# A change to a kernel

A Trainium2 kernel in raw Bass for eight cores. Each change is traced through the code before it is run; then its result is given, and at the end why.

## The inputs

From the reference program:

~~~python
kernel_name = 'mk_xattn_ffn_d4_seqx_r8_1b7636'
~~~

The reference program's inputs, by name, type and shape, before any split over the cores:

~~~text
x: float32 [8, 128, 128]
ctx_1024: float32 [8, 128, 128]
L0_xattn_in_proj_w: float32 [384, 128]
L0_xattn_in_proj_b: float32 [384]
L0_xattn_out_w: float32 [128, 128]
L0_xattn_out_b: float32 [128]
L0_ffn_ln_gamma: float32 [128]
L0_ffn_ln_beta: float32 [128]
L0_ffn_abel_w: float32 [128, 128]
L0_ffn_abel_b: float32 [128]
L0_ffn_moe_gate_w: float32 [128, 8]
L0_ffn_moe_gate_b: float32 [8]
L0_ffn_ew1: float32 [8, 128, 256]
L0_ffn_eb1: float32 [8, 256]
L0_ffn_ew2: float32 [8, 256, 128]
L0_ffn_eb2: float32 [8, 128]
L0_ffn_gens: float32 [3, 128, 128]
L0_ffn_gc_w: float32 [256, 1]
L0_ffn_gc_b: float32 [1]
L1_xattn_Wq: float32 [128, 128]
L1_xattn_bq: float32 [128]
L1_xattn_Wk: float32 [128, 128]
L1_xattn_bk: float32 [128]
L1_xattn_Wv: float32 [128, 128]
L1_xattn_bv: float32 [128]
L1_xattn_Wo: float32 [128, 128]
L1_xattn_bo: float32 [128]
L1_xattn_w1: float32 [64, 3]
L1_xattn_b1: float32 [64]
L1_xattn_w2: float32 [64, 64]
L1_xattn_b2: float32 [64]
L1_xattn_w3: float32 [1, 64]
L1_xattn_b3: float32 [1]
L1_ffn_w1: float32 [8, 512, 128]
L1_ffn_w2: float32 [8, 128, 256]
L1_ffn_router_w: float32 [8, 128]
L2_xattn_Wq: float32 [128, 128]
L2_xattn_Wk: float32 [128, 128]
L2_xattn_Wv: float32 [128, 128]
L2_xattn_Wo: float32 [128, 128]
L2_ffn_w_gate: float32 [512, 128]
L2_ffn_w_up: float32 [512, 128]
L2_ffn_w_down: float32 [128, 512]
L3_xattn_Wq: float32 [128, 512]
L3_xattn_Wkv: float32 [128, 1024]
L3_xattn_null_kv: float32 [2, 64]
L3_xattn_ln_q_g: float32 [512]
L3_xattn_ln_q_b: float32 [512]
L3_xattn_ln_out_g: float32 [512]
L3_xattn_ln_out_b: float32 [512]
L3_xattn_Wout: float32 [512, 128]
L3_ffn_gate_w: float32 [128, 8]
L3_ffn_gate_b: float32 [8]
L3_ffn_w1: float32 [8, 128, 512]
L3_ffn_b1: float32 [8, 512]
L3_ffn_w2: float32 [8, 512, 128]
L3_ffn_b2: float32 [8, 128]
~~~

## The kernel

This version passes the check below. Parts that the changes do not touch are left out, as marked.

~~~python
import concourse.bass as bass
from concourse import mybir
from contextlib import ExitStack
CORES = 8
T, D = 128, 128
NH, HD = 16, 8
GR, HG = 4, 4
E = 8
EPS = 1e-5
NEG = -1.0e30
LOG_T_MIN, LOG_T_MAX = -2.302585092994046, 2.302585092994046
LN2 = 0.6931471805599453
LOG_SCALE = -1.5 * LN2
MAGIC = 1.5 * 2.0 ** 23
LH, LD = 8, 64
INNER = LH * LD
BLOCKS = INNER // 128
SQUARINGS = 4
ROOT = 177.0 ** 0.5
X3 = 2.0 / 3.0
X1, X2 = X3 * (1 + ROOT) / 88, X3 * (1 + ROOT) / 352
X4, X5 = (-271 + 29 * ROOT) / (315 * X3), 11 * (-1 + ROOT) / (1260 * X3)
X6, X7 = 11 * (-9 + ROOT) / (5040 * X3), (89 - ROOT) / (5040 * X3 ** 2)
Y2 = (857 - 58 * ROOT) / 630
CONST_COLS = dict(ident=128, iota8=8, mask4=4, ind16=16, causal_q=128, causal_k=128)
PARAM_COLS = dict(
    l0_wq=128, l0_wk=128, l0_wv=128, l0_bq=1, l0_bk=1, l0_bv=1,
    l0_wo=128, ln_gamma=1, ln_beta=1, abel_w=128, l0_gate=8, l0_gate_b=8, l0_b2=128, gc_a=128, gc_m=128, gc_b=1,
# ... lines 29 to 33 left out
LOADS = [("l0_wq", "l0_bv"), ("l0_wo", "gc_b"), ("l1_wq", "l1_gate"), ("l2_wq", "null_v"), ("l2_wg", "l2_wd"),
         ("l3_wq", "l3_b2")]
ROW_COLS = dict(l0_bo=128, l1_bo=128, abel_b=128)
MOE_W = [(256, 256, 2), (512, 256, 0), (512, 512, 4)]
EXPERTS_PER_LOAD = 2
def places(cols):
    at, out = 0, {}
    for name, width in cols.items():
        out[name] = (at, width)
        at += width
    return out, at
CONST_AT, CONST_N = places(CONST_COLS)
PARAM_AT, PARAM_N = places(PARAM_COLS)
ROW_AT, ROW_N = places(ROW_COLS)
def build(nc, x_in, ctx_in, gens_in, consts_in, params_in, rows_in, moe0_in, moe1_in, moe2_in, out):
    fp32, bf16, u32 = mybir.dt.float32, mybir.dt.bfloat16, mybir.dt.uint32
    ALU, ACT, AX = mybir.AluOpType, mybir.ActivationFunctionType, mybir.AxisListType
    moe_in = [moe0_in, moe1_in, moe2_in]
    HG_SCALE = HD ** -0.5
    ctx = ExitStack()
    with ctx:
        def sb(name, shape, dt=fp32):
            return ctx.enter_context(nc.sbuf_tensor(name, shape, dt))
        def sem(name):
            return ctx.enter_context(nc.semaphore(name))
# ... lines 59 to 67 left out
        def experts_of(tile, m):
            return tile[:].rearrange("p (e n) -> p e n", n=sum(MOE_W[m]))
        def expert(m, e):
            if m == 2 and e >= E // 2:
                return experts_of(moe0, 2)[:, e - E // 2]
            return experts_of([moe0, moe1, moe2][m], m)[:, e]
# ... lines 74 to 77 left out
        def const(name):
            at, n = CONST_AT[name]
            return consts[:, at:at + n]
        def par(name, lo=0, n=None):
            at, width = PARAM_AT[name]
            return params[:, at + lo:at + (width if n is None else lo + n)]
        def row(name, lo=0, n=None):
            at, width = ROW_AT[name]
            return rows[:, at + lo:at + (width if n is None else lo + n)]
        ident = const("ident")
        identb = sb("identb", [128, 128], bf16)
        causq = sb("causq", [128, T], bf16)
        causk = sb("causk", [128, T], bf16)
        ones = sb("ones", [128, 128])
        log_gain = sb("log_gain", [128, 1])
        bn = sb("bn", [T, 6])
        mv = sb("mv", [T, 8, 2])
        veps = sb("veps", [T, 9])
        rstd = sb("rstd", [T, 9])
        neghalf = sb("neghalf", [128, 1])
        xn = sb("xn", [T, 8, D])
        xnT = sb("xnT", [D, 8, T])
        kT = sb("kT", [D, 3, T])
        V = sb("V", [T, 3, D])
# ... lines 102 to 105 left out
        TILE = 32
# ... lines 107 to 113 left out
        oT = sb("oT", [D, 3, T])
        F = sb("F", [128, 3, NH])
# ... lines 116 to 134 left out
        RING = 4
# ... lines 136 to 178 left out
        bank = [ctx.enter_context(nc.psum_tensor(f"bank{i}", [128, 512], fp32)) for i in range(8)]
# ... lines 180 to 182 left out
        params_loaded = [sem(f"params_loaded{i}") for i in range(len(LOADS))]
        moe_loaded = [[sem(f"moe{m}_loaded{i}") for i in range(E // EXPERTS_PER_LOAD)] for m in range(3)]
        ones_made, vz_made, caus_made, bd_made, ident_made, gamma_made, gwo_made = [sem(n) for n in (
            "ones_made", "vz_made", "caus_made", "bd_made", "ident_made", "gamma_made", "gwo_made")]
        dchain, pchain = sem("dchain"), sem("pchain")
        x_ready, mv_ready, xn_ready, xnT_ps, xnT_ready = [sem(n) for n in (
            "x_ready", "mv_ready", "xn_ready", "xnT_ps", "xnT_ready")]
        kv_ps, k_ready, km_ready, v_ready = [sem(n) for n in ("kv_ps", "k_ready", "km_ready", "v_ready")]
        q_ps, q_ready, s_ps, max_ready, st_ps, exp_ready, av_done, oT_ready, out_ps = [
            sem(n) for n in ("q_ps", "q_ready", "s_ps", "max_ready", "st_ps", "exp_ready", "av_done",
                             "oT_ready", "out_ps")]
        vz_ready, tanh_gate = sem("vz_ready"), sem("tanh_gate")
        negF_ready, w1_made, stat_ready, stat_half, feat_ready, mlp_ps, mlp_ready, logt_ready, tinv_ready, ein_ready = [sem(n) for n in (
            "negF_ready", "w1_made", "stat_ready", "stat_half", "feat_ready", "mlp_ps", "mlp_ready", "logt_ready", "tinv_ready", "ein_ready")]
        gen_ps, gen2_ready, lift_ready, mid_ready, pw_ready, sq_ps, sq_ready = [sem(n) for n in (
            "gen_ps", "gen2_ready", "lift_ready", "mid_ready", "pw_ready", "sq_ps", "sq_ready")]
        turn_ready = sem("turn_ready")
        high_summed, low_summed = sem("high_summed"), sem("low_summed")
        head_exp_ready, rstd_ps, rstd_row_ready, q_scaled = [sem(n) for n in (
            "head_exp_ready", "rstd_ps", "rstd_row_ready", "q_scaled")]
        centred_ready, late_ready = sem("centred_ready"), sem("late_ready")
        wgt_ready, wT_ps, wT_ready, bias_ps = [sem(n) for n in ("wgt_ready", "wT_ps", "wT_ready", "bias_ps")]
# ... lines 205 to 222 left out
        HALVES = [slice(0, INNER // 2), slice(INNER // 2, INNER)]
        HEAD_HALVES = [slice(0, LH // 2), slice(LH // 2, LH)]
        QET_BANKS, O3_BANKS, O3T_BANKS = [1, 0], [2, 4], [3, 1]
        SCALED = 2.0 ** -SQUARINGS
        FOURTH = X2 * SCALED ** 4
        idt6 = ident.unsqueeze(1).broadcast_to([128, 6, 128])
        def flat(a):
            return a.rearrange("p a g n -> p (a g) n")
        TURN = {0: 1, 1: 2, 2: 3, 3: 4, 4: 5, 6: 6, 7: 7}
        CHUNKS = [w2 // 128 for _, w2, _ in MOE_W]
        S_BANKS = [[0, 1, 2, 5], [0, 1, 2, 3], [0, 1, 2, 3]]
        UP_RING = [[0, 1], [0, 1, 5, 3], [0, 1, 2, 3]]
        DOWN_BANKS = [[2, 3, 2, 3, 2, 3, 2, 7], [6, 7, 2], [6, 7]]
        up_at = lambda m, e: bank[UP_RING[m][e % len(UP_RING[m])]]
        down_at = lambda m, e: bank[DOWN_BANKS[m][e % len(DOWN_BANKS[m])]][:, 0:D]
        AV_BANKS = [2, 2, 1]
        values_at, sums_at = [lambda K, i=i: bank[AV_BANKS[K]][:, T * i:T * (i + 1)] for i in range(2)]
        OUT_BANKS = [3, 5, 5]
        out_of = lambda K: bank[OUT_BANKS[K]][:, 0:D]
        ST_BANKS = [[3, 4, 0, 1], [7, 5, 4, 0], [6, 7, 5, 4]]
        RSTD_BANKS = {2: 0, 3: 6, 4: 5, 7: 6}
        RSTD_ROWS = {2: 1, 3: 2, 4: 3, 7: 4}
        LAG = [2, 3, 2]
        LATE = 6
        @block.sync
        def _(sp):
            def load_params(n):
                first, last = LOADS[n]
                lo, hi = PARAM_AT[first][0], sum(PARAM_AT[last])
                sp.dma_start(params[:, lo:hi], params_in[:, lo:hi]).then_inc(params_loaded[n], 16)
            def load_experts(m):
                for i in range(E // EXPERTS_PER_LOAD):
                    e = slice(EXPERTS_PER_LOAD * i, EXPERTS_PER_LOAD * (i + 1))
                    place, to = experts_of([moe0, moe1, moe2][m], m), e
                    if m == 2 and i >= E // EXPERTS_PER_LOAD // 2:
                        sp.wait_ge(down_ps[0], E)
                        place, to = experts_of(moe0, 2), slice(e.start - E // 2, e.stop - E // 2)
                    sp.dma_start(place[:, to, :], moe_in[m][:, e, :]).then_inc(moe_loaded[m][i], 16)
# ... lines 261 to 280 left out
        def _(pool):
            steps = [0]
            def link(ins):
                steps[0] += 1
                ins.then_inc(pchain, 1)
                pool.wait_ge(pchain, steps[0])
            def deviation(n):
                pool.wait_ge(veps_ready, n + 1 if n < 6 else n)
                nc.gpsimd.tensor_tensor(rstd[:, n:n + 1], veps[:, n:n + 1], neghalf[:], ALU.pow).then_inc(rstd_ready, 1)
            def deviation3(k):
                pool.wait_ge(ve3_ready, k + 1)
                nc.gpsimd.tensor_tensor(rs3[:, k:k + 1], ve3[:, k:k + 1], neghalf[:], ALU.pow).then_inc(rs3_ready, 1)
# ... lines 293 to 299 left out
            def value_columns(K):
                pool.wait_ge(v_ready, K + 1)
                if K:
                    pool.wait_ge(av_done, K)
                nc.gpsimd.tensor_copy(head_columns[:, :, :, 0:HD], V[:, K].rearrange("p (r s d) -> p r s d", r=GR, s=HG)).then_inc(vz_ready, 1)
            def head_keys(K):
                pool.wait_ge(k_ready, K + 1)
                pool.wait_ge(st_ps, GR * K)
                in_group(Km[:], kT[:, K]).then_inc(km_ready, 1)
            def in_group(dst, src):
                return nc.gpsimd.tensor_tensor(dst.rearrange("p (s t) -> p s t", s=HG), src.unsqueeze(1).broadcast_to([D, HG, T]),
                                               const("mask4").unsqueeze(2).broadcast_to([D, HG, T]), ALU.mult)
            def weight_quant(k):
                w = par(("l2_wg", "l2_wu", "l2_wd")[k])
                link(nc.gpsimd.tensor_scalar(wr[:, 0], w, wsc[:, 1, k:k + 1], MAGIC, ALU.mult, ALU.add))
                link(nc.gpsimd.tensor_scalar(wr[:, 1], wr[:, 0], MAGIC, 1.0, ALU.subtract, ALU.min))
                nc.gpsimd.tensor_scalar(wq[:, k, :], wr[:, 1], -1.0, None, ALU.max).then_inc(wq_ready, 1)
                pool.wait_ge(wq_ready, k + 1)
# ... lines 318 to 331 left out
            nc.gpsimd.tensor_tensor(flat(pw), flat(scaled), flat(pw), ALU.add).then_inc(low_summed, 1)
            pool.wait_ge(params_loaded[1], 16)
            nc.gpsimd.tensor_scalar(gammac[:], par("ln_gamma"), (1.0 + EPS) ** -0.5, None, ALU.mult).then_inc(gamma_made, 1)
            deviation(1)
# ... lines 336 to 348 left out
            head_keys(1)
            pool.wait_ge(params_loaded[2], 16)
            for a, gain in enumerate((1.0 / (T * T), -1.0 / T, 1.0 / ((T - 1) * T))):
                nc.gpsimd.tensor_scalar(w1f[:, a], par("t_w1", 64 * a, 64), gain, None, ALU.mult).then_inc(w1_made, 1)
# ... lines 353 to 368 left out
            weight_quant(2)
            pool.wait_ge(params_loaded[5], 16)
            nc.gpsimd.tensor_tensor(gwo, par("l3_wo").rearrange("p (j d) -> p j d", j=BLOCKS),
                                    par("lno_g").unsqueeze(2).broadcast_to([128, BLOCKS, D]), ALU.mult).then_inc(gwo_made, 1)
# ... lines 373 to 376 left out
        def _(act):
            copy = lambda dst, src: nc.scalar.activation(dst, src, ACT.Copy)
            def norm_turned(n):
                act.wait_ge(xnT_ps, TURN[n])
                src = bank[4][:, xnT_at]
                if n in (3, 7):
                    copy(rstd_row[:], src).then_inc(centred_ready, 1)
                else:
                    copy(xnT[:, n], src).then_inc(xnT_ready, 1)
            def keys_values(K, ps):
                act.wait_ge(kv_ps, K + 1)
                if K == 0:
                    act.wait_ge(params_loaded[0], 16)
                if K == 1:
                    act.wait_ge(params_loaded[2], 16)
                if K == 2:
                    copy(kT[:, K], bank[ps][:, 0:128]).then_inc(k_ready, 1)
                elif K == 1:
                    nc.scalar.activation(kT[:, K], bank[ps][:, 0:128], ACT.Identity, bias=par(f"l{K}_bk"),
                                         accum_out=ksum[:]).then_inc(k_ready, 1)
                else:
                    nc.scalar.activation(kT[:, K], bank[ps][:, 0:128], ACT.Identity, bias=par(f"l{K}_bk")).then_inc(k_ready, 1)
                if K:
                    values_copied(K, ps)
            def values_copied(K, ps):
                copy(V[:, K], bank[ps][:, 128:256]).then_inc(v_ready, 1)
            def attention(K):
                if K != 1:
# ... lines 405 to 408 left out
                if K:
                    act.wait_ge(rstd_ps, RSTD_ROWS[2 * K])
                    copy(rstd_row[:], bank[RSTD_BANKS[2 * K]][:, 0:T]).then_inc(rstd_row_ready, 1)
                else:
                    act.wait_ge(q_ps, 1)
                if K == 1:
# ... lines 415 to 427 left out
                                                        ACT.Exp, bias=negF[:, h:h + 1],
                                                        accum_out=zsum[:, 0, h:h + 1])
                        last.then_inc(stat_ready, 1)
                    act.preload_act_table(ACT.Gelu)
                    for k in range(2):
                        act.wait_ge(mlp_ps, k + 1)
                        nc.scalar.activation(tmlp[:, k, :], bank[2][0:64, NH * k:NH * (k + 1)], ACT.Gelu,
                                             bias=par(f"t_b{k + 1}")[0:64]).then_inc(mlp_ready, 1)
                    act.preload_act_table(ACT.Exp)
                    act.wait_ge(logt_ready, 1)
                    act.wait_ge(ones_made, 2)
                    act.wait_ge(st_ps, 2 * GR)
                    nc.scalar.activation(tinv[:], logt[:], ACT.Exp, scale=-1.0, bias=log_gain[:]).then_inc(tinv_ready, 1)
                    act.wait_ge(tinv_ready, 1)
                    for h in range(HG):
                        nc.scalar.activation(Ex[:, T * h:T * (h + 1)], bank[ST_BANKS[1][0]][:, T * h:T * (h + 1)], ACT.Exp,
                                             scale=tinv[:, h:h + 1]).then_inc(head_exp_ready, 1)
                    for r in range(1, GR):
                        cols = slice(HG * T * r, HG * T * (r + 1))
# ... lines 447 to 449 left out
                else:
                    if K == 0:
                        nc.scalar.activation(qT[:, 0], src, ACT.Identity, bias=par("l0_bq")).then_inc(q_ready, 1)
                        values_copied(0, 3)
                        for a in range(2):
                            act.wait_ge(gen_ps, a + 1)
                            copy(gen2[:, a], bank[6 + a][:, 0:384].rearrange("p (g n) -> p g n", g=3)).then_inc(gen2_ready, 1)
                    for r in range(GR):
                        act.wait_ge(st_ps, GR * K + r + 1)
                        if K and r == 0:
                            act.wait_ge(av_done, K)
                        nc.scalar.activation(Ex[:, HG * T * r:HG * T * (r + 1)], bank[ST_BANKS[K][r]][:], ACT.Exp,
                                             scale=HG_SCALE).then_inc(exp_ready, 1)
                    if K == 0:
                        act.preload_act_table(ACT.Gelu)
            def squared_half(k, a):
                act.wait_ge(sq_ps, 2 * k + a + 1)
                return copy(pws[(k + 1) % 2][:, a], bank[6 + a][:, 0:384].rearrange("p (g n) -> p g n", g=3))
            def linear_keys():
                act.wait_ge(kmax_ready, 3)
                for j in range(BLOCKS):
                    nc.scalar.activation(EkT[:, j], bank[6][:, T * j:T * (j + 1)], ACT.Exp, bias=km[:, 1, j:j + 1],
                                         accum_out=km[:, 2, j:j + 1])
                nc.scalar.activation(km[:, 3], km[:, 0], ACT.Exp).then_inc(ekT_ready, 1)
            def experts(m):
                if m:
                    norm_turned([1, 3, 7][m])
                def router():
                    act.wait_ge(gap_ready, m + 1)
                    if m == 1:
                        nc.scalar.activation(pr[:], lg[:, 1], ACT.Exp, bias=sm[:, 1, 0:1],
                                             accum_out=sm[:, 1, 1:2]).then_inc(gap_done, 1)
                    else:
                        nc.scalar.activation(sm[:, m, 1:2], sm[:, m, 0:1], ACT.Tanh, scale=0.5).then_inc(gap_done, 1)
# ... lines 484 to 487 left out
                for e in range(E):
                    if m != 1 and e == 3:
                        act.wait_ge(wT_ps, 1 if m == 0 else 2)
                        if m == 0:
                            copy(late_wgt[:], bank[4][:, 0:2 * T])
                        copy(wT[:], bank[4][0:E, oT_at]).then_inc(wT_ready, 1)
                    src = up_at(m, e)
                    act.wait_ge(up_ps[m], e + 1)
# ... lines 496 to 511 left out
                    if m == 1 and 2 <= e < 5:
                        act.wait_ge(params_loaded[4], 16)
                        nc.scalar.activation([qs, qe, o3][e - 2], par(("l2_wg", "l2_wu", "l2_wd")[e - 2]), ACT.Abs,
                                             accum_out=wabs[:, e - 2:e - 1]).then_inc(wabs_ready, 1)
                if m == 0:
                    act.wait_ge(yT_ps, 1)
                    copy(yT[:], bank[4][:, xnT_at]).then_inc(yT_ready, 1)
                    act.wait_ge(gz_ready, 2)
                    nc.scalar.activation(gz[:, 3:4], gz[:, 2:3], ACT.Tanh).then_inc(tanh_ready, 1)
                    act.preload_act_table(ACT.Exp)
            def bit_ffn():
                act.preload_act_table(ACT.Silu)
                act.wait_ge(gu_ps, 1)
                act.wait_ge(asc_ready, 1)
                for c in HALVES:
                    nc.scalar.activation(hgate[:, c], bank[0][:, c], ACT.Silu, scale=asc[:, 4:5]).then_inc(gate_ready, 1)
                act.preload_act_table(ACT.Exp)
            def linear_attention():
                norm_turned(6)
                act.wait_ge(lno_ps, 1)
                copy(lno, bank[6][:, 0:256].rearrange("p (k n) -> p k n", k=2)).then_inc(lno_ready, 1)
                for i, c in enumerate(HALVES):
                    act.wait_ge(qs_ready, i + 1)
                    nc.scalar.activation(qe[:, c], qs[:, c], ACT.Exp).then_inc(qe_ready, 1)
                for i, c in enumerate(HALVES):
                    act.wait_ge(qeT_ps, i + 1)
                    copy(qeT.rearrange("p j t -> p (j t)")[:, c], bank[QET_BANKS[i]][:, c]).then_inc(qeT_ready, 1)
                for i, c in enumerate(HALVES):
                    act.wait_ge(o3T_ps, i + 1)
                    copy(o3T.rearrange("p j t -> p (j t)")[:, c], bank[O3T_BANKS[i]][:, c]).then_inc(o3T_ready, 1)
                act.preload_act_table(ACT.Gelu)
            act.preload_act_table(ACT.Exp)
# ... lines 544 to 548 left out
            act.wait_ge(v3_ps, 1)
            copy(V3, bank[7][:]).then_inc(v3_ready, 1)
            attention(1)
            experts(1)
# ... lines 553 to 557 left out
        def _(dve):
            steps = [0]
            def link(ins):
                steps[0] += 1
                ins.then_inc(dchain, 1)
                dve.wait_ge(dchain, steps[0])
            def signal(ins):
                steps[0] += 1
                ins.then_inc(dchain, 1)
                return steps[0]
# ... lines 568 to 595 left out
            def series_fourth():
                dve.wait_ge(gens_loaded, 16)
                dve.wait_ge(gen2_ready, 2)
                nc.vector.scalar_tensor_tensor(flat(lift), flat(gen), X1 / (X2 * SCALED), flat(gen2), ALU.mult,
                                               ALU.add).then_inc(lift_ready, 1)
            def halves(ps):
                return [(a, bank[ps + a][:, 0:384].rearrange("p (g n) -> p g n", g=3)) for a in range(2)]
            def series_eighth():
                dve.wait_ge(gen_ps, 3)
                dve.wait_ge(high_summed, 1)
                for a, fourth in halves(6):
                    nc.vector.scalar_tensor_tensor(mid[:, a], gen2[:, a], X3 * SCALED ** 2 / FOURTH, fourth, ALU.mult, ALU.add)
                    last = nc.vector.scalar_tensor_tensor(high[:, a], fourth, X7 / X4 * FOURTH, high[:, a], ALU.mult, ALU.add)
                last.then_inc(mid_ready, 1)
            def series_sum(a):
                dve.wait_ge(gen_ps, 4 + a)
                dve.wait_ge(low_summed, 1)
                nc.vector.scalar_tensor_tensor(pw[:, a], bank[6 + a][:, 0:384].rearrange("p (g n) -> p g n", g=3), X4 * FOURTH,
                                               pw[:, a], ALU.mult, ALU.add).then_inc(pw_ready, 1)
# ... lines 615 to 627 left out
            def rotation_step(k):
                dve.wait_ge(sq_ps, 2 * SQUARINGS + k)
                nc.vector.tensor_copy([rot23, rot][k][:, 0:D], bank[6][:, 0:128]).then_inc(sq_ready, 1)
                if k == 1:
                    dve.wait_ge(sq_ready, SQUARINGS + 2)
                    nc.vector.scalar_tensor_tensor(gjunk[:, 1], rot[:, 0:D], 1.0, par("gc_m"), ALU.mult, ALU.mult,
                                                   accum_out=rot[:, D:D + 1]).then_inc(sq_ready, 1)
            def attention(K):
                layer_norm(2 * K)
                if K == 0:
                    dve.wait_ge(consts_loaded, 16)
                    nc.vector.tensor_copy(identb[:], ident).then_inc(ident_made, 1)
                    masked_keys()
                if K:
                    if K == 1:
                        dve.wait_ge(xnT_ps, TURN[2])
                        nc.vector.tensor_copy(xnT[:, 2], bank[4][:, xnT_at]).then_inc(xnT_ready, 1)
                        linear_key_maxima()
                    dve.wait_ge(rstd_row_ready, K)
                    dve.wait_ge(q_ps, K + 1)
                    if K == 1:
                        nc.vector.scalar_tensor_tensor(qscaled[:], bank[4][:, q_at], HG_SCALE, rstd_row[:], ALU.mult,
# ... lines 650 to 655 left out
                else:
                    for r in range(GR):
                        dve.wait_ge(s_ps, GR * K + r + 1)
                        nc.vector.tensor_reduce(negmb[:, K // 2, HG * r:HG * (r + 1)],
                                                bank[S_BANKS[K][r]][:].rearrange("p (s t) -> p s t", s=HG), AX.X, ALU.max,
# ... lines 661 to 666 left out
                link(nc.vector.reciprocal(rinv[:], sums_at(K)))
                nc.vector.tensor_tensor(oT[:, K], values_at(K), rinv[:], ALU.mult).then_inc(oT_ready, 1)
                if K == 0:
                    series_sum(0)
                dve.wait_ge(out_ps, K + 1)
            def residual(K):
                sums[0] += 1
                nc.vector.tensor_copy(x[:], out_of(K)).then_inc(x_ready, 1)
            def link_x(ins):
                sums[0] += 1
                ins.then_inc(x_ready, 1)
                dve.wait_ge(x_ready, sums[0])
            sums = [0]
            def masked_keys():
                dve.wait_ge(params_loaded[0], 16)
                dve.wait_ge(k_ready, 1)
                nc.vector.tensor_tensor(Km[:].rearrange("p (s t) -> p s t", s=HG), kT[:, 0].unsqueeze(1).broadcast_to([D, HG, T]),
                                        mask, ALU.mult).then_inc(km_ready, 1)
            def statistics():
                def squares(first, end):
                    dve.wait_ge(stat_half, 1) if end == NH - 2 else dve.wait_ge(stat_ready, (end - 1) // HG + 1)
                    for h in range(first, end):
                        e = Ein[:, T * h:T * (h + 1)]
                        last = nc.vector.scalar_tensor_tensor(Ex[:, T * h:T * (h + 1)], e, 1.0, e, ALU.mult, ALU.mult,
                                                              accum_out=zsum[:, 1, h:h + 1])
                    return last
# ... lines 693 to 695 left out
                def maxima(r):
                    dve.wait_ge(s_ps, GR + r + 1)
                    nc.vector.tensor_reduce(negF[:, HG * r:HG * (r + 1)], bank[S_BANKS[1][r]][:].rearrange("p (s t) -> p s t", t=T),
                                            AX.X, ALU.max, negate=True).then_inc(negF_ready, 1)
# ... lines 700 to 706 left out
                squares(NH - HG, NH - 2)
                dve.wait_ge(stat_ready, GR)
                inverse = signal(nc.vector.reciprocal(zrec[:, 0], zsum[:, 0]))
                squares(NH - 2, NH - 1)
# ... lines 711 to 721 left out
                for r in range(1, GR):
                    dve.wait_ge(st_ps, GR + r + 1)
                    nc.vector.tensor_tensor(Ein[:, HG * T * r:HG * T * (r + 1)].rearrange("p (s t) -> p s t", s=HG),
                                            bank[ST_BANKS[1][r]][:].rearrange("p (s t) -> p s t", s=HG),
# ... lines 726 to 728 left out
            def linear_key_maxima():
                dve.wait_ge(kT3_ps, 1)
                dve.wait_ge(params_loaded[3], 16)
                nc.vector.tensor_reduce(km[:, 0], bank[6][:].rearrange("p (j t) -> p j t", j=BLOCKS), AX.X,
                                        ALU.max).then_inc(kmax_ready, 1)
            def linear_key_shift():
                dve.wait_ge(kmax_ready, 1)
                link(nc.vector.tensor_tensor(km[:, 0], km[:, 0], par("null_k"), ALU.max))
                nc.vector.tensor_scalar(km[:, 1], km[:, 0], -1.0, None, ALU.mult).then_inc(kmax_ready, 1)
                dve.wait_ge(kmax_ready, 2)
                nc.vector.tensor_tensor(km[:, 0], par("null_k"), km[:, 1], ALU.add).then_inc(kmax_ready, 1)
            def linear_sums():
                dve.wait_ge(ekT_ready, 1)
                link(nc.vector.tensor_tensor(km[:, 2], km[:, 2], km[:, 3], ALU.add))
                link(nc.vector.reciprocal(km[:, 4], km[:, 2]))
                nc.vector.tensor_scalar(km[:, 4], km[:, 4], 8.0, None, ALU.mult).then_inc(null_ready, 1)
# ... lines 745 to 830 left out
            def gated_first(t):
                src = up_at(1, t)
                dve.wait_ge(tanh_gate, t + 1)
                if t >= RING:
                    dve.wait_ge(down_ps[1], t - RING + 1)
                gates[t] = signal(nc.vector.scalar_tensor_tensor(hg[:, t % RING], hg[:, t % RING], 1.0, src[:, 0:256], ALU.add,
                                                                 ALU.mult))
            def gated(t):
                dve.wait_ge(dchain, gates[t])
                nc.vector.tensor_tensor(hs[:, t % RING, 0:256], up_at(1, t)[:, 256:512], hg[:, t % RING], ALU.mult)\
                    .then_inc(h_ready[1], 1)
            gates = {}
            def gate_scores(m):
                dve.wait_ge(lg_ps, m + 1)
                src = bank[4][:, lg_at]
                s = sm[:, m]
                if m == 1:
                    link(nc.vector.tensor_copy(lg[:, 1], src))
                    nc.vector.tensor_reduce(s[:, 0:1], lg[:, 1], AX.X, ALU.max, negate=True).then_inc(gap_ready, 1)
                else:
                    link(nc.vector.tensor_tensor(lg[:, m], src, par("l0_gate_b" if m == 0 else "l3_gate_b"), ALU.add))
                    link(nc.vector.max(mx[:, m], lg[:, m]))
                    nc.vector.tensor_tensor(s[:, 0:1], mx[:, m, 1:2], mx[:, m, 0:1], ALU.subtract).then_inc(gap_ready, 1)
            def top_softmax(m, first, second):
                weights, inverse, total = lg[:, m], sm[:, m, 2:3], sm[:, m, 1:2]
                dve.wait_ge(gap_done, m + 1)
                inverted = signal(nc.vector.reciprocal(inverse, total))
                first()
                dve.wait_ge(dchain, inverted)
                halved = signal(nc.vector.tensor_scalar(weights, pr[:], inverse, 0.5, ALU.mult, ALU.mult))
                second()
                dve.wait_ge(dchain, halved)
                link(nc.vector.max(mx[:, m], weights))
# ... lines 864 to 883 left out
            def wgt_step(ins, m):
                ins.then_inc(wgt_ready, 1)
                dve.wait_ge(wgt_ready, m + 1)
            def weight_scales():
                dve.wait_ge(wtot_ps, 1)
                link(nc.vector.tensor_scalar(wsc[:, 0], bank[4][:, 0:3], 1.0 / (D * 512), 1e-5, ALU.mult, ALU.max))
                nc.vector.reciprocal(wsc[:, 1], wsc[:, 0]).then_inc(wsc_ready, 1)
            def quant_scales(sc, guard):
                link(nc.vector.tensor_scalar(sc[:, 1:2], sc[:, 0:1], guard, 1.0 / 127.0, ALU.max, ALU.mult))
                link(nc.vector.reciprocal(sc[:, 2:3], sc[:, 1:2]))
# ... lines 894 to 981 left out
        def _(pe):
            mm = nc.tensor.matmul
            def keys_values(K, ps):
                wk, wv = par(f"l{K}_wk"), par(f"l{K}_wv")
                if K == 0:
                    pe.wait_ge(ctx_loaded, 16)
                    pe.wait_ge(params_loaded[0], 16)
                mm(bank[ps][:, 0:128], wk, ctxT[:], start=True, stop=True)
                mm(bank[ps][:, 128:256], ctxT[:], wv, start=True, stop=True).then_inc(kv_ps, 1)
            def turn_norm(n):
                pe.wait_ge(xn_ready, n + 1)
                nc.tensor.transpose(bank[4][:, xnT_at], xn[:, n], ident).then_inc(xnT_ps, 1)
            def scale_row(n):
                pe.wait_ge(rstd_ready, n + 1 if n < 6 else n)
                mm(bank[RSTD_BANKS[n]][:, 0:T], rstd[:, n:n + 1].broadcast_to([T, D]), ident, start=True,
                   stop=True).then_inc(rstd_ps, 1)
            def attention(K):
# ... lines 999 to 1015 left out
                def scores(r):
                    rr = slice(32 * r, 32 * r + 32)
                    dst = bank[S_BANKS[K][r]]
                    mm(dst[:], qT[rr, K // 2], Km[rr], start=K < 2, stop=True).then_inc(s_ps, 1)
                def scores_turned(*groups):
                    for s in range(HG):
                        cols = slice(T * s, T * (s + 1))
                        for r in groups:
                            rr = slice(32 * r, 32 * r + 32)
                            mm(bank[ST_BANKS[K][r]][:, cols], Km[rr, cols], qT[rr, K // 2], start=K < 2 and s == 0,
                               stop=True, skip_group_check=True)
                def less_maxima(r):
                    if K == 1:
                        pe.wait_ge(negF_ready, r + 1)
                    else:
                        pe.wait_ge(max_ready, GR * (K // 2) + r + 1)
                    dst = bank[ST_BANKS[K][r]]
                    for s in range(HG):
                        h = HG * r + s
                        shift, unit = (negF[:, h:h + 1], ident) if K == 1 else (negmb[:, K // 2, h:h + 1], identb[:])
                        last = mm(dst[:, T * s:T * (s + 1)], shift.broadcast_to([T, T]), unit,
                                  start=False, stop=True, skip_group_check=True)
                    last.then_inc(st_ps, 1)
                def values(r):
                    if r == 0:
                        pe.wait_ge(vz_ready, K + 1)
                    if K != 1 or r:
                        pe.wait_ge(exp_ready, g + r + 1)
                    def onto(dst, s, left, first):
                        tile, h = slice(TILE * s, TILE * (s + 1)), HG * r + s
                        return mm(dst[tile], left, Ex[:, T * h:T * (h + 1)], start=first, stop=True, skip_group_check=True)
                    for s in range(HG):
                        if K == 1 and r == 0:
                            pe.wait_ge(head_exp_ready, s + 1)
                        onto(values_at(K), s, Vz[:, TILE * (HG * r + s):TILE * (HG * r + s + 1)], r == 0)
                    for s in range(HG):
                        last = onto(sums_at(K), s, Oz[:, TILE * r:TILE * (r + 1)], False)
                    if r == GR - 1:
                        last.then_inc(av_done, 1)
                pe.wait_ge(q_ready, K + 1)
                pe.wait_ge(km_ready, K + 1)
                if K == 1:
# ... lines 1058 to 1071 left out
                    pe.wait_ge(w1_made, 3)
                    hidden = bank[2][0:64, 0:NH]
                    for k in range(2):
                        mm(hidden, w1f[0:1, 2], neghalf[0:1].broadcast_to([1, NH]), start=k == 0, stop=False)
                    pe.wait_ge(feat_ready, 1)
                    mm(hidden, w1f[:, 0], F[:, 0], start=False, stop=False)
                    mm(hidden, w1f[:, 1], negF[:], start=False, stop=False)
                    pe.wait_ge(feat_ready, 2)
                    mm(hidden, w1f[:, 2], F[:, 2], start=False, stop=True).then_inc(mlp_ps, 1)
                    keep_clock(2, 1)
                    pe.wait_ge(mlp_ready, 1)
                    mm(bank[2][0:64, NH:2 * NH], par("t_w2")[0:64], tmlp[:, 0], start=True, stop=True).then_inc(mlp_ps, 1)
                    keep_clock(1, 1)
                    mm(bank[3][:, 0:NH], ones[0:1], par("t_b3")[0:1].broadcast_to([1, NH]), start=True, stop=False)
                    pe.wait_ge(mlp_ready, 2)
                    mm(bank[3][:, 0:NH], par("t_w3")[0:64], tmlp[:, 1], start=False, stop=True).then_inc(mlp_ps, 1)
                    pe.wait_ge(ek_ready, 1)
                    pe.wait_ge(v3_ready, 1)
                    for j in range(BLOCKS):
                        cols = slice(128 * j, 128 * (j + 1))
                        last = mm(bank[6][:, cols], Ek[:, cols], V3[:, cols], start=True, stop=True)
                    last.then_inc(ctx_ps, 1)
                    for r in range(GR):
                        values(r)
                elif K == 0:
# ... lines 1097 to 1101 left out
                    for k in range(3):
                        last = nc.tensor.transpose(bank[7][:, 128 * k:128 * (k + 1)], gen2[:, 0, k, :], ident)
                    last.then_inc(gen_ps, 1)
                    pe.wait_ge(ident_made, 1)
                    less_maxima(0)
                    less_maxima(1)
                    scores_turned(2, 3)
                    less_maxima(2)
                    less_maxima(3)
                    values(0)
                    values(1)
                    pe.wait_ge(lift_ready, 1)
                    product(gen2, lift, 6).then_inc(gen_ps, 1)
                    values(2)
                    values(3)
                else:
                    for r in range(GR):
                        scores(r)
                    causal_turned(3)
# ... lines 1121 to 1129 left out
                if K < 2:
                    pe.wait_ge(rows_loaded, 16)
                    pe.wait_ge(params_loaded[1], 16)
                    mm(out_of(K), par(f"l{K}_bv").broadcast_to([D, T]), par(f"l{K}_wo"), start=True, stop=False)
                    mm(out_of(K), ones[0:1, 0:T], row(f"l{K}_bo"), start=False, stop=False)
                pe.wait_ge(x_loaded, 16) if K == 0 else pe.wait_ge(x_ready, 2 * K)
                mm(out_of(K), ident, x[:], start=K == 2, stop=False)
                if K == 0:
                    pe.wait_ge(mid_ready, 1)
                    for a in range(2):
                        product_half(mid, high, 6, a).then_inc(gen_ps, 1)
                pe.wait_ge(oT_ready, K + 1)
                mm(out_of(K), oT[:, K], par(f"l{K}_wo"), start=False, stop=True).then_inc(out_ps, 1)
            def causal(r):
                mm(bank[S_BANKS[2][r]][:], identb[:], causq[:].unsqueeze(1).broadcast_to([128, HG, T]), start=True, stop=False)
            def causal_turned(r):
                mm(bank[ST_BANKS[2][r]][:], identb[:], causk[:].unsqueeze(1).broadcast_to([128, HG, T]), start=True, stop=True)
            def keep_clock(n, ps=7):
                for _ in range(n):
                    mm(bank[ps][:, 0:128], ones[:], ones[:], start=True, stop=True)
            def linear_keys():
                pe.wait_ge(params_loaded[3], 16)
                for j in range(BLOCKS):
                    last = mm(bank[6][:, T * j:T * (j + 1)], par("l3_wk", 128 * j, 128), ctxT[:], start=True, stop=True)
                last.then_inc(kT3_ps, 1)
            def linear_values():
                pe.wait_ge(params_loaded[3], 16)
                mm(bank[7][:], ctxT[:], par("l3_wv"), start=True, stop=True).then_inc(v3_ps, 1)
            def product_half(left, right, ps, a):
                for k in range(3):
                    last = mm(bank[ps + a][:, 128 * k:128 * k + 128], left[:, 1 - a, k, :], right[:, a, k, :], start=True,
                              stop=True)
                return last
            def product(left, right, ps):
                product_half(left, right, ps, 0)
                return product_half(left, right, ps, 1)
# ... lines 1166 to 1179 left out
            def turned(k):
                pe.wait_ge(turn_ready, k)
                for i in range(3):
                    last = nc.tensor.transpose(bank[7][:, 128 * i:128 * (i + 1)], pws[(k + 1) % 2][:, 0, i, :], ident)
                last.then_inc(sq_ps, 1)
            def rotation_step(k):
                pe.wait_ge(sq_ready, SQUARINGS + k)
                mm(bank[6][:, 0:128], pw[:, 1, 1 - k, :], pw[:, 0, 2, :] if k == 0 else rot23[:], start=True,
                   stop=True).then_inc(sq_ps, 1)
            def experts(m):
# ... lines 1190 to 1198 left out
                def router():
                    mm(bank[4][:, lg_at], xnT[:, n], par(["l0_gate", "l1_gate", "l3_gate"][m]), start=True,
                       stop=True).then_inc(lg_ps, 1)
                if m == 0:
                    router()
                    mm(bank[5][:, 0:128], ones[0:1, 0:T], row("abel_b"), start=True, stop=False)
                    mm(bank[5][:, 0:128], xnT[:, n], par("abel_w"), start=False, stop=True).then_inc(abel_ps, 1)
                def up(e):
                    ring = len(UP_RING[m])
                    if e % EXPERTS_PER_LOAD == 0:
                        pe.wait_ge(moe_loaded[m][e // EXPERTS_PER_LOAD], 16)
                    if e >= ring:
                        pe.wait_ge(h_ready[m], e - ring + 1)
                    for c in range(w1 // 128):
                        cols = slice(128 * c, 128 * (c + 1))
                        last = mm(up_at(m, e)[:, cols], expert(m, e)[:, cols], xnT[:, n], start=True, stop=True)
                    last.then_inc(up_ps[m], 1)
# ... lines 1216 to 1229 left out
                def router_turned():
                    pe.wait_ge(wgt_ready, m + 1)
                    if m == 0:
                        pe.wait_ge(abel_ready, 1)
                        for i in range(2):
                            mm(bank[4][:, T * i:T * (i + 1)], wgt[:, 0, LATE + i:LATE + i + 1].broadcast_to([T, D]), ident,
                               start=True, stop=True)
                    nc.tensor.transpose(bank[4][0:E, oT_at], wgt[:, m], ident).then_inc(wT_ps, 1)
                def second_biases():
                    pe.wait_ge(wT_ready, 1 if m == 0 else 2)
                    mm(bank[5][:, 0:D], wT[:], par("l0_b2" if m == 0 else "l3_b2")[0:E], start=True, stop=True).then_inc(bias_ps, 1)
# ... lines 1241 to 1259 left out
                if m == 0:
# ... lines 1261 to 1266 left out
                    pe.wait_ge(yT_ready, 1)
                    mm(bank[5][:, 128:129 + D], yT[:], rot[:], start=False, stop=True).then_inc(r_ps, 1)
            def bit_ffn():
                pe.wait_ge(xq_ready, 1)
# ... lines 1271 to 1289 left out
            def linear_attention():
                turn_norm(6)
                keep_clock(2)
                pe.wait_ge(params_loaded[5], 16)
                pe.wait_ge(xnT_ready, TURN[6])
                for i, c in enumerate(HALVES):
# ... lines 1296 to 1332 left out
            attention(0)
            pe.wait_ge(params_loaded[2], 16)
            keys_values(1, 2)
            squaring(0)
# ... lines 1337 to 1358 left out
def kernel(**inputs):
# ... lines 1360 to 1362 left out
    g = {k: np.asarray(v) for k, v in inputs.items()}
    def col(v):
        v = np.reshape(v, (-1,))
        if v.shape[0] < 128:
            v = np.concatenate([v, np.zeros((128 - v.shape[0],), v.dtype)])
        return np.reshape(v, (-1, 128)).T
    def wide(v, k=128):
        return np.broadcast_to(np.reshape(v, (1, -1)), (k, v.size))
    def pad(a):
        return np.concatenate([a, np.zeros((128 - a.shape[0], a.shape[1]), a.dtype)])
    def chunks(a):
        return np.concatenate(np.split(a, a.shape[0] // 128), axis=1)
    def by_tiles(a):
        return a.reshape(GR, HG, HD, -1).transpose(1, 0, 2, 3).reshape(D, -1)
    p = {}
    w, b = g["L0_xattn_in_proj_w"], g["L0_xattn_in_proj_b"]
    for n, c in enumerate("qkv"):
        p[f"l0_w{c}"] = w[D * n:D * (n + 1)].T
    p["l0_wo"] = by_tiles(g["L0_xattn_out_w"].T)
    p["l0_bq"], p["l0_bk"], p["l0_bv"] = col(b[0:D]), col(b[D:2 * D]), by_tiles(col(b[2 * D:]))
    p["ln_gamma"], p["ln_beta"] = col(g["L0_ffn_ln_gamma"]), col(g["L0_ffn_ln_beta"])
    p["abel_w"] = g["L0_ffn_abel_w"]
    p["l0_gate"], p["l0_gate_b"] = g["L0_ffn_moe_gate_w"], wide(g["L0_ffn_moe_gate_b"])
    p["gc_a"], p["gc_m"], p["gc_b"] = wide(g["L0_ffn_gc_w"][:D]), wide(g["L0_ffn_gc_w"][D:]), wide(g["L0_ffn_gc_b"])
    for c in "qkv":
        p[f"l1_w{c}"], p[f"l2_w{c}"] = g[f"L1_xattn_W{c}"].T, g[f"L2_xattn_W{c}"].T
    p["l1_wo"], p["l2_wo"] = by_tiles(g["L1_xattn_Wo"].T), by_tiles(g["L2_xattn_Wo"].T)
    p["l1_bq"], p["l1_bk"], p["l1_bv"] = [col(g[f"L1_xattn_b{c}"]) for c in "qkv"]
    p["l1_bv"] = by_tiles(p["l1_bv"])
    p["t_w1"] = wide(np.ascontiguousarray(g["L1_xattn_w1"].T))
    p["t_b1"], p["t_b2"] = col(g["L1_xattn_b1"]), col(g["L1_xattn_b2"])
    p["t_w2"] = pad(g["L1_xattn_w2"].T)
    p["t_w3"] = pad(np.broadcast_to(g["L1_xattn_w3"].T, (64, 128)))
    p["t_b3"] = wide(g["L1_xattn_b3"])
    p["l1_gate"] = g["L1_ffn_router_w"].T
    p["l2_wg"], p["l2_wu"], p["l2_wd"] = g["L2_ffn_w_gate"].T, g["L2_ffn_w_up"].T, chunks(g["L2_ffn_w_down"].T)
    p["l3_wq"], p["l3_wk"], p["l3_wv"] = g["L3_xattn_Wq"], g["L3_xattn_Wkv"][:, :INNER], g["L3_xattn_Wkv"][:, INNER:]
    p["l3_wo"] = chunks(g["L3_xattn_Wout"])
# ... lines 1401 to 1416 left out
    def first(w1):
        return w1.transpose(1, 0, 2)
    def second(w2):
        e, h, d = w2.shape
        return w2.reshape(e, h // 128, 128, d).transpose(2, 0, 1, 3).reshape(128, e, h // 128 * d)
    def first_bias(b1):
        return b1.reshape(b1.shape[0], -1, 128).transpose(2, 0, 1)
# ... lines 1424 to 1434 left out
    args = [nc.dram_tensor(k, a.shape, mybir.dt.from_np(a.dtype), kind="ExternalInput").ap() for k, a in in_maps[0].items()]
    args.append(nc.dram_tensor("out", (T, D), mybir.dt.float32, kind="ExternalOutput").ap())
# ... lines 1437 to 1440 left out
~~~

## The check

Each version is built for the chip and then run in the instruction-level simulator with its race detector on. The run must end, and the outputs must be finite and agree with the reference within bounds. A version can fail by a data race, a semaphore race, a deadlock, NaN or inf, wrong values, a read of memory that it has not written, or a refusal by the build. The simulator fills memory that was never written with NaN and refuses most reads of bytes that still belong to an earlier tile. The race detector takes semaphore waits and drains, with what follows from them, as order. Queue order serves between TensorE's matmuls and transposes, except in the row-tile case below; on another engine it does not order a compute instruction's write after an earlier compute instruction's read, whatever the distance. It also counts as data races, when nothing orders them, two engines on one PSUM bank and 32-partition quadrant, reads included; two matmuls from different row tiles of one tiling mode into one bank and quadrant; and two Pool instructions in which different Q7 cores both read or both write the same 16 partitions, the cores being counted from each operand's start partition. A wait on an engine's compute instruction covers its earlier compute instructions. Most reads of SBUF or PSUM bytes last written under another tensor's name are refused, padding included.

## Change 1, to the kernel above

~~~diff
--- before.py
+++ after.py
@@ -86,6 +86,8 @@
             return rows[:, at + lo:at + (width if n is None else lo + n)]
         ident = const("ident")
         identb = sb("identb", [128, 128], bf16)
+        ident_by_tile = sb("ident_by_tile", [128, 128])
+        wo_by_tile = sb("wo_by_tile", [D, 3, D])
         causq = sb("causq", [128, T], bf16)
         causk = sb("causk", [128, T], bf16)
         ones = sb("ones", [128, 128])
@@ -192,6 +194,7 @@
             sem(n) for n in ("q_ps", "q_ready", "s_ps", "max_ready", "st_ps", "exp_ready", "av_done",
                              "oT_ready", "out_ps")]
         vz_ready, tanh_gate = sem("vz_ready"), sem("tanh_gate")
+        wo_ps, wo_ready = sem("wo_ps"), sem("wo_ready")
         negF_ready, w1_made, stat_ready, stat_half, feat_ready, mlp_ps, mlp_ready, logt_ready, tinv_ready, ein_ready = [sem(n) for n in (
             "negF_ready", "w1_made", "stat_ready", "stat_half", "feat_ready", "mlp_ps", "mlp_ready", "logt_ready", "tinv_ready", "ein_ready")]
         gen_ps, gen2_ready, lift_ready, mid_ready, pw_ready, sq_ps, sq_ready = [sem(n) for n in (
@@ -434,6 +437,8 @@
                         nc.scalar.activation(tmlp[:, k, :], bank[2][0:64, NH * k:NH * (k + 1)], ACT.Gelu,
                                              bias=par(f"t_b{k + 1}")[0:64]).then_inc(mlp_ready, 1)
                     act.preload_act_table(ACT.Exp)
+                    act.wait_ge(wo_ps, 3)
+                    copy(wo_by_tile[:, 1:3], bank[1][:, 0:2 * D].rearrange("p (k n) -> p k n", k=2)).then_inc(wo_ready, 1)
                     act.wait_ge(logt_ready, 1)
                     act.wait_ge(ones_made, 2)
                     act.wait_ge(st_ps, 2 * GR)
@@ -461,6 +466,8 @@
                         nc.scalar.activation(Ex[:, HG * T * r:HG * T * (r + 1)], bank[ST_BANKS[K][r]][:], ACT.Exp,
                                              scale=HG_SCALE).then_inc(exp_ready, 1)
                     if K == 0:
+                        act.wait_ge(wo_ps, 1)
+                        copy(wo_by_tile[:, 0], bank[5][:, 0:D]).then_inc(wo_ready, 1)
                         act.preload_act_table(ACT.Gelu)
             def squared_half(k, a):
                 act.wait_ge(sq_ps, 2 * k + a + 1)
@@ -637,6 +644,8 @@
                 if K == 0:
                     dve.wait_ge(consts_loaded, 16)
                     nc.vector.tensor_copy(identb[:], ident).then_inc(ident_made, 1)
+                    nc.vector.tensor_copy(ident_by_tile[:].rearrange("p (s r d) -> p s r d", s=HG, r=GR),
+                                          ident.rearrange("p (r s d) -> p s r d", r=GR, s=HG)).then_inc(ident_made, 1)
                     masked_keys()
                 if K:
                     if K == 1:
@@ -1078,7 +1087,8 @@
                     mm(hidden, w1f[:, 1], negF[:], start=False, stop=False)
                     pe.wait_ge(feat_ready, 2)
                     mm(hidden, w1f[:, 2], F[:, 2], start=False, stop=True).then_inc(mlp_ps, 1)
-                    keep_clock(2, 1)
+                    output_weights(1, 1, 0)
+                    output_weights(2, 1, D)
                     pe.wait_ge(mlp_ready, 1)
                     mm(bank[2][0:64, NH:2 * NH], par("t_w2")[0:64], tmlp[:, 0], start=True, stop=True).then_inc(mlp_ps, 1)
                     keep_clock(1, 1)
@@ -1108,6 +1118,7 @@
                     scores_turned(2, 3)
                     less_maxima(2)
                     less_maxima(3)
+                    output_weights(0, 5, 0)
                     values(0)
                     values(1)
                     pe.wait_ge(lift_ready, 1)
@@ -1139,7 +1150,12 @@
                     for a in range(2):
                         product_half(mid, high, 6, a).then_inc(gen_ps, 1)
                 pe.wait_ge(oT_ready, K + 1)
-                mm(out_of(K), oT[:, K], par(f"l{K}_wo"), start=False, stop=True).then_inc(out_ps, 1)
+                pe.wait_ge(wo_ready, 1 if K == 0 else 2)
+                mm(out_of(K), oT[:, K], wo_by_tile[:, K], start=False, stop=True).then_inc(out_ps, 1)
+            def output_weights(K, ps, at):
+                pe.wait_ge(ident_made, 2)
+                pe.wait_ge(params_loaded[K + 1], 16)
+                mm(bank[ps][:, at:at + D], ident_by_tile[:], par(f"l{K}_wo"), start=True, stop=True).then_inc(wo_ps, 1)
             def causal(r):
                 mm(bank[S_BANKS[2][r]][:], identb[:], causq[:].unsqueeze(1).broadcast_to([128, HG, T]), start=True, stop=False)
             def causal_turned(r):
@@ -1372,23 +1388,19 @@
         return np.concatenate([a, np.zeros((128 - a.shape[0], a.shape[1]), a.dtype)])
     def chunks(a):
         return np.concatenate(np.split(a, a.shape[0] // 128), axis=1)
-    def by_tiles(a):
-        return a.reshape(GR, HG, HD, -1).transpose(1, 0, 2, 3).reshape(D, -1)
     p = {}
     w, b = g["L0_xattn_in_proj_w"], g["L0_xattn_in_proj_b"]
     for n, c in enumerate("qkv"):
         p[f"l0_w{c}"] = w[D * n:D * (n + 1)].T
-    p["l0_wo"] = by_tiles(g["L0_xattn_out_w"].T)
-    p["l0_bq"], p["l0_bk"], p["l0_bv"] = col(b[0:D]), col(b[D:2 * D]), by_tiles(col(b[2 * D:]))
+    p["l0_wo"] = g["L0_xattn_out_w"].T
+    p["l0_bq"], p["l0_bk"], p["l0_bv"] = col(b[0:D]), col(b[D:2 * D]), col(b[2 * D:])
     p["ln_gamma"], p["ln_beta"] = col(g["L0_ffn_ln_gamma"]), col(g["L0_ffn_ln_beta"])
     p["abel_w"] = g["L0_ffn_abel_w"]
     p["l0_gate"], p["l0_gate_b"] = g["L0_ffn_moe_gate_w"], wide(g["L0_ffn_moe_gate_b"])
     p["gc_a"], p["gc_m"], p["gc_b"] = wide(g["L0_ffn_gc_w"][:D]), wide(g["L0_ffn_gc_w"][D:]), wide(g["L0_ffn_gc_b"])
-    for c in "qkv":
+    for c in "qkvo":
         p[f"l1_w{c}"], p[f"l2_w{c}"] = g[f"L1_xattn_W{c}"].T, g[f"L2_xattn_W{c}"].T
-    p["l1_wo"], p["l2_wo"] = by_tiles(g["L1_xattn_Wo"].T), by_tiles(g["L2_xattn_Wo"].T)
     p["l1_bq"], p["l1_bk"], p["l1_bv"] = [col(g[f"L1_xattn_b{c}"]) for c in "qkv"]
-    p["l1_bv"] = by_tiles(p["l1_bv"])
     p["t_w1"] = wide(np.ascontiguousarray(g["L1_xattn_w1"].T))
     p["t_b1"], p["t_b2"] = col(g["L1_xattn_b1"]), col(g["L1_xattn_b2"])
     p["t_w2"] = pad(g["L1_xattn_w2"].T)
~~~

### Trace

1. The hunks, in order.
 - Two new SBUF tensors: `ident_by_tile` [128,128] fp32 and `wo_by_tile` [128,3,128] fp32.
 - Two new semaphores: `wo_ps`, `wo_ready`.
 - ACT, K=1 branch: after the Exp preload, wait `wo_ps` 3 and copy `bank[1][:, 0:256]` into `wo_by_tile[:, 1:3]`, `wo_ready` +1.
 - ACT, K=0: after four exps, wait `wo_ps` 1 and copy `bank[5][:, 0:128]` into `wo_by_tile[:, 0]`, `wo_ready` +1.
 - DVE, K=0: permuted copy of `ident` into `ident_by_tile`, a second `ident_made` increment.
 - PE, K=1: `keep_clock(2, 1)` becomes `output_weights(1, 1, 0)` and `output_weights(2, 1, D)`.
 - PE, K=0: `output_weights(0, 5, 0)` before `values(0)`.
 - PE: the output matmul waits `wo_ready` and reads `wo_by_tile[:, K]`; `output_weights` is defined.
 - Host: `by_tiles` is gone; `wo` and `bv` come in plain head order.

2. Space: 512 + 1536 = 2048 bytes per partition are added. The total cannot be formed from the printed lines.

3. Is the permutation the right one? The old host row order was reshape(r,s,d) then transpose to (s,r,d), so new row 32s+8r+d held old row 32r+8s+d. `ident_by_tile` column 32s+8r+d is `ident` column 32r+8s+d, with its one in partition 32r+8s+d. A matmul is `lhsT.T @ rhs`, so output row 32s+8r+d is `wo` row 32r+8s+d. For s=1, r=2, d=0: row 48 receives row 72, which is what the host did. `values` places head 4r+s in tile s, matching that layout.

4. The bias terms: `mm(out_of(K), par(f"l{K}_bv")..., par(f"l{K}_wo"))` contracts over partitions. Both operands were permuted before and neither is now, so the sum is unchanged. The `"qkvo"` loop still fills `l1_wo` and `l2_wo`.

5. `ident_made`: DVE increments it for `identb`, then for `ident_by_tile`. VectorE is a strict FIFO, so `wait_ge(ident_made, 1)` is met by `identb`, and `output_weights` waits for 2. The copy reads `ident` after `consts_loaded` 16. The 4-D pattern keeps the partition in dim 0, and source and destination both start at quadrant 0. Nothing is wrong here.

6. Parameter waits: `params_loaded[K + 1]` gives load 1 for K=0 ("l0_wo" to "gc_b"), load 2 for K=1 ("l1_wq" to "l1_gate") and load 3 for K=2 ("l2_wq" to "null_v"). The exact places of `l1_wo` and `l2_wo` lie in the omitted table lines, though their names fit these ranges.

7. K=0, bank 5: does the new matmul collide with a reader? `S_BANKS[0][3]` is 5, reduced by DVE for r=3. `less_maxima(3)` waits `max_ready` 4 just before `output_weights(0, 5, 0)`, so that read has finished. ACT copies bank 5 after `wo_ps` 1. PE issues `values` into bank 2 and products into banks 6 and 7, then waits `wo_ready` 1 before the output matmul. Every later bank 5 use on PE, such as the `abel_b` matmul, follows that wait. Lines 1121 to 1129 are left out and are not judged.

8. K=0 circular wait? ACT waits `wo_ps` 1 after its fourth exp. PE issues that matmul after `less_maxima(3)`, which does not need the copy. PE's values need `exp_ready`, incremented before the ACT wait. No cycle is visible.

9. K=1 writes: `output_weights(1, 1, 0)` fills bank 1 columns 0:128, with `wo_ps` reaching 2. `output_weights(2, 1, D)` fills columns 128:256, with `wo_ps` reaching 3. Both have `start=True`. By the Trainium skill's page on PSUM, the second clears only the bank's bits and not its data, and nothing accumulates afterwards, so the first result stays intact at this point. The removed `keep_clock(2, 1)` carried no wait.

10. What does PE do with bank 1 after that? The following lines are:
 - `pe.wait_ge(mlp_ready, 1)`
 - `mm(bank[2][0:64, NH:2 * NH], ...).then_inc(mlp_ps, 1)`, so `mlp_ps` = 2
 - `keep_clock(1, 1)`
 - `mm(bank[3][:, 0:NH], ones[0:1], ...)`
 - `pe.wait_ge(mlp_ready, 2)`
 `keep_clock(n, ps=7)` with n=1, ps=1 runs `mm(bank[1][:, 0:128], ones[:], ones[:], start=True, stop=True)`. It writes exactly the columns that hold permuted `l1_wo`. In the passing version no printed line read bank 1 at this time; the change adds a reader.

11. Is that write ordered before or after the ACT copy? The ACT sequence is: wait `mlp_ps` 1, Gelu, `mlp_ready` 1; wait `mlp_ps` 2, Gelu, `mlp_ready` 2; preload; wait `wo_ps` 3; copy bank 1; wait `logt_ready`.
 - Write after copy: this would need PE to wait for `wo_ready` 2 before `keep_clock(1, 1)`. The only wait in between is `mlp_ready` 1, which precedes the copy. The `wo_ready` 2 wait is far later, at the output matmul.
 - Copy after write: this would need ACT to have waited on a PE increment issued at or after `keep_clock`. It has waited on `mlp_ps` 2 and `wo_ps` 3, both issued before it. `mlp_ps` 3 comes after it, but ACT's printed waits do not include 3 before the copy. `logt_ready`, the wait that could follow from it, comes after the copy.
 Neither direction is ordered. PE writes and ACT reads the same bytes, and the same bank and all four quadrants, with no order.

12. What would the values be? `keep_clock` follows the `mlp_ps` 2 matmul directly, while ACT still has a Gelu and a table preload to run, so the overwrite most likely lands first. `wo_by_tile[:, 1]` would then be 128.0 everywhere, the product of ones with ones over 128 rows. Layer 1's output would be wrong. Columns 128:256, holding `l2_wo`, would survive.

13. The rest of K=1 and K=2: bank 1 was previously the score bank for heads 4 to 7. The stat lines that release it are partly left out, but `keep_clock(2, 1)` wrote the same bank at the same point. `output_weights(2, 1, D)` touches other columns of that bank, a matter the per-bank rule covers equally. The final waits of `wo_ready` 2 for K=1 and K=2 match two increments in all, so no hang appears. `wo_by_tile[:, 1:3]` and its source are both [128,2,128].

14. Weighing: the permutation, semaphore counts and K=0 bank use hold. The retained `keep_clock(1, 1)` writes bank 1 columns 0:128 between the weight permutation and ACT's copy, with no semaphore ordering the two, whatever the schedule. Wrong values would follow as a consequence, but the unordered pair is met first, at the copy in `attention(1)`. The forecast is a data race on bank 1 between TensorE and ScalarE.

Verdict before the run: it fails with a data race (chance of passing: 3 in 100).

### Result

The version failed with a data race.

~~~text
PsumBankConflict: PSUM bank conflict (core 0): Activation READ(bank1) and the earlier PE WRITE(bank1) both use PSUM bank 1, partitions 0-31, and nothing orders them: the earlier instruction is PE instruction #246 and engine Activation is only synchronized with PE instructions through #245.
Prior Instruction I-1283 :  PE Matmult out=[dt.float32@bank1_set:[[512, 128], [1, 128]]] in=[dt.float32@ones_set:[[128, 128], [1, 128]], dt.float32@ones_set:[[128, 128], [1, 128]]] start_tensor_calc=True stop_tensor_calc=True tile_size=(128, 128) tile_position=(0, 0) 
Current Instruction I-310 : ACT Activation wait:S[wo_ps]>=3 out=[dt.float32@wo_by_tile_set+128:[[384, 128], [1, 256]]] in=[dt.float32@bank1_set:[[512, 128], [1, 256]], 0, 1, 0] func=ActivationFunctionType.Copy  update:S[wo_ready]++1
~~~

## Trying a fix

Steps 10 and 11 found this fault. PE instruction #246, the `ones` by `ones` matmul into `bank1` columns 0:128, is `keep_clock(1, 1)`. ACT's copy, waiting `wo_ps` >= 3, is synchronized only through #245. The repair must keep that filler matmul off bank 1; bank 3 is already written next, without a wait between.

~~~diff
--- before.py
+++ after.py
@@ -1092,5 +1092,5 @@
                     pe.wait_ge(mlp_ready, 1)
                     mm(bank[2][0:64, NH:2 * NH], par("t_w2")[0:64], tmlp[:, 0], start=True, stop=True).then_inc(mlp_ps, 1)
-                    keep_clock(1, 1)
+                    keep_clock(1, 3)
                     mm(bank[3][:, 0:NH], ones[0:1], par("t_b3")[0:1].broadcast_to([1, NH]), start=True, stop=False)
                     pe.wait_ge(mlp_ready, 2)
~~~

Bank 1 then keeps both permuted weights until ACT's copy, and its next printed PE use follows the `wo_ready` 2 wait. The filler writes bank 3 just before the `t_b3` matmul, whose `start=True` overwrites columns 0:16, so earlier readers of bank 3 must already be ordered before it. The remaining risks are the left-out lines: another use of bank 1 or bank 5, the SBUF total, or a parameter's place. They weigh little. Chance of passing: 88 in 100.

The patched version passed the check.

The pass confirms that the only unordered pair the check met was the filler matmul against ACT's copy, and that bank 3 can take the filler there; the patched version was not run on a chip. The patch cures the fault: bank 1 keeps both weights until the copy. It adds no wait and gives up neither an overlap nor a part of the change. The try's "must" is too strict, since an order would also do: with the filler left on bank 1, PE could wait for `wo_ready` 2, which ACT's copy raises, before the filler. No other printed place needs mending.

## Why change 1 failed

The deciding rule comes from the check's statement: two engines that use one PSUM bank and 32-partition quadrant need an order, reads included. Before the change, no printed line read bank 1 between the clock matmuls and their overwriting.

A chip could be harmed too, depending on timing. By the Trainium skill's page on PSUM, a write and a read that overlap in time on one bank and quadrant collide with a hardware error and bad read data. If the ones matmul lands first, columns 0:128 hold 128.0 in place of the reordered `l1_wo` (not run).

The trace in hindsight. The forecast was right, and steps 10 and 11 decided it. Step 12's "most likely lands first" is an estimate for a chip; the message calls the PE write the earlier one, but that is the simulator's order and settles nothing for a chip. Steps 6, 7 and 13 leave the parameter table, lines 1121 to 1129 and part of the statistics code open. The pass of the patched version settles for the check that the bank 5 use, the row permutation, `ident_made`, the parameter waits, the space and the `wo_ready` counts hold. The trace named no independent second fault; the wrong values of step 12 go away once the filler leaves bank 1.

To carry over. When a dummy clock-keeping matmul's bank is given real data to be read by another engine, check every remaining dummy write to that bank. Each that shares a 32-partition quadrant with the read must be ordered before the read, for instance by a wait that covers that write or a later compute instruction of its engine, and then must not overwrite the data's columns once the data is in them; or it must be ordered after the read, for instance by a wait of the writing engine on the reader.
